# A change to a kernel

A Trainium2 kernel in raw Bass. Each change is traced through the code before it is run; then its result is given, and at the end why.

## The inputs

The reference program's inputs, by name, type and shape:

~~~text
x: float32 [128, 128, 128]
adj: int32 [128, 128, 128]
L0_gnn_W: float32 [128, 128]
L0_gnn_a_1: float32 [128, 1]
L0_gnn_a_2: float32 [128, 1]
L0_gnn_a_12: float32 [128, 128]
L0_gnn_W_1: float32 [128, 128]
L0_gnn_W_2: float32 [128, 128]
L0_ffn_W1: float32 [128, 512]
L0_ffn_b1: float32 [512]
L0_ffn_Wg: float32 [512, 8]
L0_ffn_bg: float32 [8]
L0_ffn_Wd: float32 [8, 512, 128]
L0_ffn_bd: float32 [8, 128]
~~~

## The kernel

This version passes the check below. Parts that the changes do not touch are left out, as marked.

~~~python
from contextlib import ExitStack
import concourse.bass as bass
from concourse import mybir
F32 = mybir.dt.float32
I32 = mybir.dt.int32
BF16 = mybir.dt.bfloat16
F32R = mybir.dt.float32r
ALU = mybir.AluOpType
ACT = mybir.ActivationFunctionType
AX = mybir.AxisListType
QUAD = 32
P = 128
TPG = 4
RING = 4
SLOPE = 0.2
NEG = -9.0e15
OPEN = 1.0e30
EPS = 1e-5
ROW = 132
PROB, TOKEN, MEAN, RSTD = 128, 129, 130, 131
class Group:
    def __init__(self, n, ring):
        self.n, self.ring = n, ring % RING
        self.two = self.ring % 2
def slots(eng, emit, n_groups, depth, peeled):
    looped = (n_groups - peeled) // RING * RING
    for t in range(peeled):
        emit(Group(t, t))
    with eng.Fori(peeled // RING, (peeled + looped) // RING) as k:
        for j in range(RING):
            emit(Group(k * RING + j, j))
    for t in range(peeled + looped, n_groups + depth):
        emit(Group(t, t))
def back(t, by, n_groups):
    n = t.n - by
    if isinstance(n, int) and not 0 <= n < n_groups:
        return None
    return Group(n, t.ring - by)
def after(eng, sem, g, ago=0, per=1, last=None):
    n = (g.n - ago + 1) * per
    if isinstance(n, int):
        if n <= 0:
            return
        if last is not None:
            n = min(n, last * per)
    eng.wait_ge(sem, n)
def build(nc, x, adj, g_w, g_a1, g_a2, g_a12, g_w1, g_w2, f_w1, f_b1, f_wg, f_bg, f_wd, f_bd, rows, out):
    NB = x.shape[0]
    C = x.shape[2]
    HID = f_w1.shape[1]
    NE = f_wd.shape[0]
    NCH = HID // P
    NG = NB // TPG
    N = TPG * P
    TOKENS = NB * P
    REGION = TOKENS + P
    NT = TOKENS // P + NE
    NQ = NT // TPG
# ... lines 59 to 61 left out
    with ctx:
        def sb(name, shape, dt=F32):
            return ctx.enter_context(nc.sbuf_tensor(name, shape, dt))
        def sem(name):
            return ctx.enter_context(nc.semaphore(name))
# ... lines 67 to 79 left out
        wd = sb("wd", [P, NE * NCH * C])
        bd = sb("bd", [3, NE * C])
        bd_rest = sb("bd_rest", [3, NE * C])
        bd_hi, bd_mid = sb("bd_hi", [3, NE * C], BF16), sb("bd_mid", [3, NE * C], BF16)
        bd_low, bd_some = sb("bd_low", [3, NE * C], BF16), sb("bd_some", [3, NE * C], BF16)
        bd3 = sb("bd3", [3, NE * C], BF16)
        ident = sb("ident", [P, P])
        ones_row = sb("ones_row", [1, P])
        before = sb("before", [P, P], BF16)
# ... lines 89 to 106 left out
        used_spare = [0]
        xb = sb("xb", [P, RING, TPG, C])
        adjb = sb("adjb", [P, 2, TPG, P], I32)
        maskb = sb("maskb", [P, 2, TPG, P])
# ... lines 111 to 164 left out
        cx_hi, cx_lo = xT_hi, xT_lo
        cout = xb
        ctok = desti
        ps = ctx.enter_context(nc.psum_tensor("ps", [P, 8, 512], F32))
        B_TR, B_G, B_L, B_F2, B_SM, B_H, B_HID = 0, 1, 2, 3, 4, 5, 6
        B_Y = 2
# ... lines 171 to 176 left out
        def bank(b):
            return ps[:, b, :].rearrange("p (t c) -> p t c", t=TPG)
        gat_loaded, w_loaded, bd_loaded, wd_loaded = (sem(n) for n in ("gat_loaded", "w_loaded", "bd_loaded", "wd_loaded"))
        w1_parts, bd_parts = sem("w1_parts"), sem("bd_parts")
        ident_ok = sem("ident_ok")
        consts = sem("consts")
        setup_pe, setup_dve = sem("setup_pe"), sem("setup_dve")
        x_in = [sem(f"x_in{i}") for i in range(RING)]
        adj_in = [sem(f"adj_in{i}") for i in range(2)]
        names = ["stats", "var_eps", "rstd_ok", "fn_ok", "fT_ps", "fT_ok", "g_ps", "gT_ok", "f2_ps", "f2_ok", "vcol_ok",
# ... lines 187 to 191 left out
        S = {n: sem(n) for n in names}
# ... lines 193 to 200 left out
        C_ = {n: sem("c_" + n) for n in ["xn", "xT_ps", "x_hi", "x_lo", "hid_ps", "hid", "y_ps", "out", "turn", "ids"]}
        def hold(eng, *waits):
            waits = [w for w in waits if w]
            for s, n in waits:
                eng.wait_ge(s, n)
            if any(not isinstance(n, int) for _, n in waits):
                one = spare[:, used_spare[0]:used_spare[0] + 1]
                used_spare[0] += 1
                if eng.engine == mybir.EngineType.Pool:
                    nc.gpsimd.tensor_tensor(one, half[0:1, 0:1], half[0:1, 0:1], ALU.add)
                else:
                    nc.vector.memset(one, 0.0)
        def plain(eng, wait):
            if wait:
                eng.wait_ge(*wait)
        def of(sem_, g, ago=0, per=1):
            n = (g.n - ago + 1) * per
            return None if isinstance(n, int) and n <= 0 else (sem_, n)
        def landed(sem_, g, per, ago=0):
            if isinstance(g.n, int):
                n = ((g.n - g.two) // 2 + 1 - ago // 2) * 16 * per
                return (sem_, n) if n > 0 else None
            return (sem_, (g.n + (2 - g.two - ago)) * (8 * per))
        block = ctx.enter_context(nc.Block())
        x_g = x.rearrange("(g t) n c -> g n t c", t=TPG)
        adj_g = adj.rearrange("(g t) n m -> g n t m", t=TPG)
        out_rows = out.rearrange("b n c -> (b n) c")
        N_LOADS = 14
        def pad(eng, experts):
            eng.wait_ge(pads_ready, 1)
            for e in experts:
                r = eng.value_load(next_row[0:1, e:e + 1], min_val=0, max_val=NE * REGION - P)
                eng.dma_start(rows[bass.ds(r, P), :], padrow[:]).then_inc(pads_sent, 16)
        def scratch_full(eng):
            for s in sent:
                eng.wait_ge(s, 16 * TPG * NG // 2)
            eng.wait_ge(pads_sent, 16 * NE)
            eng.wait_ge(pad0_sent, 16)
            eng.wait_ge(row_tab_ok, 1)
        @block.sync
        def _(sp):
            def load_weights(n):
                if n == 0:
                    for dst, src in ((w_sb[:], g_w), (a12_sb[:], g_a12), (a_sb[:, 0:1], g_a1), (a_sb[:, 1:2], g_a2),
                                     (w2v[:, 0:C], g_w2), (bg[0:1, :], f_bg.rearrange("(o e) -> o e", o=1))):
                        sp.dma_start(dst, src, allow_slow_non_contiguous=True).then_inc(gat_loaded, 16)
                if n == 1:
                    sp.wait_ge(consts, 26)
                    for dst, src in ((w1g[:], g_w1), (w1f[:], f_w1), (b1f[:], f_b1.rearrange("(h p) -> p h", p=P)),
                                     (wg[:, :, 0:NE], f_wg.rearrange("(h p) e -> p h e", p=P))):
                        sp.dma_start(dst, src, allow_slow_non_contiguous=True).then_inc(w_loaded, 16)
                if n == 3:
                    for k in range(3):
                        sp.dma_start(bd[k:k + 1, :], f_bd.rearrange("(o e) c -> o (e c)", o=1)).then_inc(bd_loaded, 16)
                    sp.dma_start(wd[:].rearrange("p (e h c) -> p e h c", e=NE, h=NCH),
                                 f_wd.rearrange("e (h p) c -> p e h c", p=P)).then_inc(wd_loaded, 16)
            def load(t):
                g = back(t, 0, NG)
                if g is None:
                    return
                after(sp, S["elu_pos"], g, RING)
                sp.dma_start(xb[:, g.ring], x_g[g.n] if isinstance(g.n, int) else
                             x_g[bass.ds(g.n, 1)].rearrange("o n t c -> (o n) t c")).then_inc(x_in[g.ring], 16)
                if isinstance(g.n, int) and g.n == 0:
                    load_weights(0)
                after(sp, S["mask_ok"], g, 2)
                sp.dma_start(adjb[:, g.two], adj_g[g.n] if isinstance(g.n, int) else
                             adj_g[bass.ds(g.n, 1)].rearrange("o n t c -> (o n) t c")).then_inc(adj_in[g.two], 16)
                if isinstance(g.n, int) and g.n > 0:
                    load_weights(g.n)
            slots(sp, load, NG, 0, PEEL1)
            pad(sp, range(0, NE, 2))
            scratch_full(sp)
            def load_rows(t):
                q = back(t, 0, NQ)
                if q is None:
                    return
                after(sp, C_["out"], q, RING)
                for b in range(TPG // 2 if isinstance(q.n, int) and q.n < RING else TPG):
                    r = sp.value_load(row_tab[0:1, bass.ds(q.n * TPG + b, 1)], min_val=0, max_val=NE * REGION)
                    sp.dma_start(crow[:, q.ring, b, :], rows[bass.ds(r, P), :]).then_inc(rows_in[q.ring], 16)
            slots(sp, load_rows, NQ, 0, PEEL2)
            for i in range(2):
                sp.wait_ge(out_sent[i], 16 * TPG * NQ // 2)
        @block.gpsimd
        def _(pool):
            nc.gpsimd.memset(ident[:], 0.0).then_inc(ident_ok, 1)
            pool.wait_ge(ident_ok, 1)
            nc.gpsimd.affine_select(out=ident[:], in_=ident[:], compare_op=ALU.not_equal, fill=1.0, base=0,
                                    pattern=[[-1, P]], channel_multiplier=1).then_inc(ident_ok, 1)
            nc.gpsimd.memset(before[:], 0.0).then_inc(consts, 1)
            nc.gpsimd.memset(ones_bf[:], 1.0).then_inc(consts, 1)
            nc.gpsimd.memset(ones_row[:], 1.0).then_inc(consts, 1)
            nc.gpsimd.memset(half[:], -0.5).then_inc(consts, 1)
            nc.gpsimd.memset(upto[:], 1.0).then_inc(consts, 1)
            nc.gpsimd.memset(padrow[:], 0.0).then_inc(consts, 1)
            nc.gpsimd.iota(first_i[:], pattern=[[-1, NE]], base=NE, channel_multiplier=0).then_inc(consts, 1)
            nc.gpsimd.iota(carry_i[:], pattern=[[REGION, NE]], base=0, channel_multiplier=0).then_inc(consts, 1)
            nc.gpsimd.iota(part_i[:], pattern=[[0, 1]], base=0, channel_multiplier=1).then_inc(consts, 1)
            nc.gpsimd.iota(tile_i[:], pattern=[[1, NT]], base=0, channel_multiplier=0).then_inc(consts, 1)
            nc.gpsimd.iota(tok_i[:], pattern=[[P, TPG]], base=0, channel_multiplier=1).then_inc(consts, 1)
            nc.gpsimd.memset(wg[:], 0.0).then_inc(consts, 1)
            nc.gpsimd.memset(pick[:], 0.0).then_inc(consts, 1)
            pool.wait_ge(consts, 13)
            nc.gpsimd.affine_select(out=before[:], in_=before[:], compare_op=ALU.is_ge, fill=1.0, base=0,
                                    pattern=[[-1, P]], channel_multiplier=1).then_inc(consts, 1)
            nc.gpsimd.affine_select(out=upto[:], in_=upto[:], compare_op=ALU.is_ge, fill=0.0, base=0,
                                    pattern=[[1, NE], [-1, NE]], channel_multiplier=0).then_inc(consts, 1)
# ... lines 309 to 322 left out
            def power(t, by, stats, var_eps, ve_, var_of, out_of, done, used):
                g = back(t, by, NG)
                if g is None:
                    return
                hold(pool, of(S[stats], g))
                nc.gpsimd.tensor_scalar(ve_[:, g.two], var_of(g), EPS, None, ALU.add).then_inc(S[var_eps], 1)
                hold(pool, of(S[var_eps], g), of(S[used], g, 2))
                nc.gpsimd.tensor_tensor(out_of(g), ve_[:, g.two], half[:], ALU.pow).then_inc(S[done], 1)
            def add(t):
                g = back(t, 4, NG)
                if g is None:
                    return
                after(pool, S["elu_pos"], g)
                after(pool, S["elu_neg"], g)
                plain(pool, landed(sent[g.two], g, TPG, RING))
                nc.gpsimd.tensor_tensor(rowb[:, g.ring, :, 0:C], ex[:, g.two], rr[:, g.two],
                                        ALU.add).then_inc(S["x2_ok"], 1)
            def number(t):
                g = back(t, 6, NG)
                if g is None:
                    return
                hold(pool, of(S["x2_ok"], g), of(S["tok_next"], g, 1))
                nc.gpsimd.tensor_copy(rowb[:, g.ring, :, TOKEN].bitcast(I32), tok[:]).then_inc(S["tok_ok"], 1)
                hold(pool, of(S["tok_ok"], g))
                nc.gpsimd.tensor_scalar(tok[:], tok[:], float(N), None, ALU.add).then_inc(S["tok_next"], 1)
            def send(t, tiles):
                g = back(t, 7, NG)
                if g is None:
                    return
                if tiles[0] == 0:
                    hold(pool, of(S["desti_ok"], g), of(S["prob_ok"], g), of(S["rstd2_ok"], g),
                         of(S["tok_ok"], g), landed(sent[g.two], g, TPG, 2))
                for b in tiles:
                    nc.gpsimd.indirect_dma_start(
                        rows[:, :], bass.IndirectOffsetOnAxis(desti[:, g.ring, b:b + 1], 0), rowb[:, g.ring, b, :], None,
                        bounds_check=NE * REGION - 1, oob_is_err=False).then_inc(sent[g.two], 16)
            def slot(t):
                send(t, (0, 1))
                add(t)
                send(t, (2, 3))
                power(t, 4, "stats2", "var_eps2", ve2, lambda g: rowb[:, g.ring, :, RSTD],
                      lambda g: rowb[:, g.ring, :, RSTD], "rstd2_ok", "xn_ok")
                power(t, 0, "stats", "var_eps", ve, lambda g: mv[:, g.two, :, 1],
                      lambda g: rstd[:, g.two], "rstd_ok", "fn_ok")
                number(t)
            slots(pool, slot, NG, DEPTH1, PEEL1)
            def send_out(t):
# ... lines 370 to 375 left out
                nc.gpsimd.tensor_tensor(turn[:, q.ring:q.ring + 1], half[0:1, 0:1], half[0:1, 0:1],
                                        ALU.add).then_inc(C_["turn"], 1)
                for b in range(TPG):
                    nc.gpsimd.indirect_dma_start(
                        out_rows[:, :],
                        bass.IndirectOffsetOnAxis(ctok[:, q.ring, b:b + 1], 0),
                        cout[:, q.ring, b, :], None,
                        bounds_check=TOKENS - 1, oob_is_err=False).then_inc(out_sent[q.two], 16)
            slots(pool, send_out, NQ, DEPTH2, PEEL2)
        @block.tensor
        def _(pe):
            pe.wait_ge(ident_ok, 2)
            pe.wait_ge(gat_loaded, 16 * 6)
            nc.tensor.transpose(ps[:, 0, 0:P], w_sb[:], ident[:])
            nc.tensor.transpose(ps[:, 0, P:2 * P], a12_sb[:], ident[:]).then_inc(setup_pe, 1)
            pe.wait_ge(consts, 26)
            pe.wait_ge(setup_dve, 2)
# ... lines 393 to 398 left out
            def t_fT(t):
                g = back(t, 1, NG)
                if g is None:
                    return
                after(pe, S["fn_ok"], g)
                after(pe, S["leaky_ok"], g, 2)
                for b in range(TPG):
                    m = nc.tensor.transpose(bank(B_L)[:, b, :], fn[:, g.two, b, :], ident[:])
                m.then_inc(S["fT_ps"], 1)
            def t_g(t):
                g = back(t, 1, NG)
                if g is None:
                    return
                after(pe, S["fT_ok"], g)
                after(pe, S["gT_ok"], g, 1)
                after(pe, S["gS_ok"], g, 5)
                nc.tensor.matmul(ps[:, B_G, :], pair[:], fT[:, g.ring], start=True, stop=True).then_inc(S["g_ps"], 1)
            def t_f2(t):
                g = back(t, 2, NG)
                if g is None:
                    return
                after(pe, S["f2_ok"], g, 1)
                after(pe, S["pos_ok"], g, 5)
                after(pe, S["carried"], g, 5)
                for b in range(TPG):
                    m = nc.tensor.matmul(ps_f2[:, b, :] if b < F2_IN else ps_f2b[:, 0, :],
                                         fT[:, g.ring, b * P:(b + 1) * P], w2v[:], start=True, stop=True)
                m.then_inc(S["f2_ps"], 1)
            def t_lg(t):
                g = back(t, 2, NG)
                if g is None:
                    return
                after(pe, S["gT_ok"], g)
                after(pe, S["fT_ok"], g, -1, last=NG)
                after(pe, S["leaky_ok"], g, 1)
                for b in range(TPG):
                    m = nc.tensor.matmul(bank(B_L)[:, b, :], gT[:, g.two, b * P:(b + 1) * P],
                                         fT[:, g.ring, b * P:(b + 1) * P], start=True, stop=True)
                m.then_inc(S["lg_ps"], 1)
            def t_pT(t):
                g = back(t, 3, NG)
                if g is None:
                    return
                after(pe, S["probs_n"], g)
                after(pe, S["xT_ok"], g, 2)
                after(pe, S["xlo_ok"], g, 2)
                for b in range(TPG):
                    m = nc.tensor.transpose(bank(B_TR)[:, b, :], pr[:, g.two, b, :], ident[:])
                m.then_inc(S["pT_ps"], 1)
            def t_hout(t):
                g = back(t, 3, NG)
                if g is None:
                    return
                if isinstance(g.n, int) and g.n == 0:
                    pe.wait_ge(w_loaded, 16 * 4)
                after(pe, S["pT_ok"], g)
# ... lines 455 to 462 left out
            def t_xT(t):
                g = back(t, 5, NG)
                if g is None:
                    return
                after(pe, S["xn_ok"], g)
                after(pe, S["pT_ok"], g, -1, last=NG)
                for b in range(TPG):
                    m = nc.tensor.transpose(bank(B_TR)[:, b, :], xn2[:, g.two, b, :], ident[:])
                m.then_inc(S["xT_ps"], 1)
            def hidden(h, hi, lo):
                acc, w_hi, w_lo = ps[:, B_HID + h % 2, :], w1_hi[:, h * P:(h + 1) * P], w1_lo[:, h * P:(h + 1) * P]
                nc.tensor.matmul(acc, w_hi, hi, start=True, stop=False)
                nc.tensor.matmul(acc, w_lo, hi, start=False, stop=False)
                return nc.tensor.matmul(acc, w_hi, lo, start=False, stop=True)
            def t_hid(t, chunks):
                g = back(t, 5, NG)
                if g is None:
                    return
                if isinstance(g.n, int) and g.n == 0:
                    pe.wait_ge(w1_parts, 2)
                after(pe, S["xT_ok"], g)
                after(pe, S["xlo_ok"], g)
                for h in chunks:
                    n = g.n * NCH + h - 1
                    if not (isinstance(n, int) and n <= 0):
                        pe.wait_ge(S["hid_ok"], n)
                    hidden(h, xT_hi[:, g.two], xT_lo[:, g.two]).then_inc(S["hid_ps"], 1)
            def t_gcol(t):
                g = back(t, 6, NG)
                if g is None:
                    return
                after(pe, S["hid_ok"], g, 0, NCH)
                after(pe, S["gT_ok"], g, -4, last=NG)
                after(pe, S["gS_ok"], g, 1)
                for h in range(NCH):
                    m = nc.tensor.matmul(ps[QUAD * h:QUAD * (h + 1), B_G, :], wg[:, h, :], hT[:, g.two, h, :],
                                         start=True, stop=True)
                m.then_inc(S["gcol_ps"], 1)
            def t_gate(t):
                g = back(t, 6, NG)
                if g is None:
                    return
                after(pe, S["gS_ok"], g)
                after(pe, S["pos_ok"], g, 1)
                after(pe, S["carried"], g, 1)
                after(pe, S["f2_ok"], g, -4, last=NG)
                for b in range(TPG):
                    m = nc.tensor.matmul(ps_gate[:, b, :], gS[:, g.two, b * P:(b + 1) * P], pick[:],
                                         start=True, stop=True)
                m.then_inc(S["gate_ps"], 1)
            def t_rank(t):
                g = back(t, 6, NG)
                if g is None:
                    return
                after(pe, S["hot_ok"], g)
                for b in range(TPG):
                    nc.tensor.matmul(ps_rank[:, b, :], before[:], hot[:, g.two, b, :], start=True, stop=(b == 0))
                    for a in range(b):
                        nc.tensor.matmul(ps_rank[:, b, :], ones_bf[:], hot[:, g.two, a, :], start=False,
                                         stop=(a == b - 1))
                for b in range(TPG):
                    m = nc.tensor.matmul(ps_tot, ones_bf[:], hot[:, g.two, b, :], start=(b == 0), stop=(b == TPG - 1))
                m.then_inc(S["rank_ps"], 1)
            def slot(t):
                t_gcol(t)
                t_xT(t)
                t_fT(t)
                t_f2(t)
                t_lg(t)
                t_pT(t)
                t_hid(t, (0,))
                t_gate(t)
                t_hid(t, (1,))
                t_g(t)
                t_hid(t, (2, 3))
                t_hout(t)
                t_rank(t)
            slots(pe, slot, NG, DEPTH1, PEEL1)
            pe.wait_ge(wd_tab_ok, 1)
            pe.wait_ge(wd_loaded, 16)
            pe.wait_ge(bd_parts, 7)
            def c_xT(t):
                q = back(t, 1, NQ)
                if q is None:
                    return
                after(pe, C_["xn"], q)
                after(pe, C_["x_lo"], q, 1)
                for b in range(TPG):
                    m = nc.tensor.transpose(bank(B_TR)[:, b, :], cxn[:, q.two, b, :], ident[:])
                m.then_inc(C_["xT_ps"], 1)
            def c_hid(t, h):
                q = back(t, 2, NQ)
                if q is None:
                    return
                after(pe, C_["x_hi"], q)
                after(pe, C_["x_lo"], q)
                n = q.n * NCH + h - 1
                if not (isinstance(n, int) and n <= 0):
                    pe.wait_ge(C_["hid"], n)
                hidden(h, cx_hi[:, q.two], cx_lo[:, q.two]).then_inc(C_["hid_ps"], 1)
            def c_experts(t):
                q = back(t, 3, NQ)
                if q is None:
                    return
                return nc.values_load_multi_w_load_instructions(
                    wd_tab[0:1, bass.ds(q.n * TPG, TPG)], [mybir.EngineType.PE], min_val=0, max_val=NE - 1)[1]
            def c_y(t, experts, b):
                q = back(t, 3, NQ)
                if q is None:
                    return
                w = experts[b]
                after(pe, C_["hid"], q, 0, NCH)
                after(pe, C_["out"], q, 2)
                nc.tensor.matmul(bank(B_Y + q.two)[:, b, :], ones_bf[0:3, :], bd3[:, bass.ds(w * C, C)],
                                 start=True, stop=False)
                for h in range(NCH):
                    m = nc.tensor.matmul(bank(B_Y + q.two)[:, b, :], chT[:, q.two, h, b * P:(b + 1) * P],
                                         wd[:, bass.ds(w * (NCH * C) + h * C, C)], start=False,
                                         stop=(h == NCH - 1))
                m.then_inc(C_["y_ps"], 1)
            def slot_c(t):
                experts = c_experts(t)
                c_hid(t, 0)
                c_y(t, experts, 0)
                c_hid(t, 1)
                c_y(t, experts, 1)
                c_xT(t)
                c_hid(t, 2)
                c_y(t, experts, 2)
                c_hid(t, 3)
                c_y(t, experts, 3)
            slots(pe, slot_c, NQ, DEPTH2, PEEL2)
        @block.scalar
        def _(act):
            act.wait_ge(setup_dve, 7)
            def a_fT(t):
                g = back(t, 1, NG)
                if g is None:
                    return
                after(act, S["fT_ps"], g)
                after(act, S["hout_ps"], g, RING)
                nc.scalar.copy(fT[:, g.ring], ps[:, B_L, :]).then_inc(S["fT_ok"], 1)
            def a_gT(t):
                g = back(t, 1, NG)
                if g is None:
                    return
                after(act, S["g_ps"], g)
                after(act, S["lg_ps"], g, 2)
                nc.scalar.activation(gT[:, g.two], ps[:, B_G, :], ACT.Identity, bias=uv[:, 0:1]).then_inc(S["gT_ok"], 1)
            def a_mask(t):
                g = back(t, 1, NG)
                if g is None:
                    return
                plain(act, landed(adj_in[g.two], g, 1))
                after(act, S["masked"], g, 2)
                nc.scalar.activation(maskb[:, g.two], adjb[:, g.two], ACT.Copy, bias=-OPEN,
                                     scale=2.0 * OPEN).then_inc(S["mask_ok"], 1)
            def a_pT(t):
                g = back(t, 3, NG)
                if g is None:
                    return
                after(act, S["pT_ps"], g)
                after(act, S["hout_ps"], g, 2)
                nc.scalar.copy(pT[:, g.two], ps[:, B_TR, :]).then_inc(S["pT_ok"], 1)
            def a_gS(t):
                g = back(t, 6, NG)
                if g is None:
                    return
                after(act, S["gcol_ps"], g)
                after(act, S["gate_ps"], g, 2)
                nc.scalar.copy(gS[:, g.two], ps[:, B_G, :]).then_inc(S["gS_ok"], 1)
            def a_relu(t):
                g = back(t, 2, NG)
                if g is None:
                    return
                after(act, S["lg_ps"], g)
                after(act, S["vcol_ok"], g)
                after(act, S["leaky_ok"], g, 2)
                for b in range(TPG):
                    m = nc.scalar.activation(relu[:, g.two, b, :], bank(B_L)[:, b, :], ACT.Relu,
                                             bias=vcol[:, g.two, b:b + 1], scale=1.0 - SLOPE)
                m.then_inc(S["relu_ok"], 1)
            def a_exp(t):
                g = back(t, 3, NG)
                if g is None:
                    return
                after(act, S["nmax_ok"], g)
                after(act, S["pT_ps"], g, 2)
                after(act, S["rsum_ok"], g, 2)
                for b in range(TPG):
                    nc.scalar.activation(pr[:, g.two, b, :], lg[:, g.two, b, :], ACT.Exp, bias=nmax[:, g.two, b:b + 1],
                                         accum_out=psumr[:, g.two, b:b + 1]).then_inc(S["probs"], 1)
            def a_expm(t):
                g = back(t, 4, NG)
                if g is None:
                    return
                after(act, S["hout_ps"], g)
                after(act, S["x2_ok"], g, 2)
                nc.scalar.activation(ex[:, g.two], bank(B_H), ACT.Exp).then_inc(S["expm"], 1)
            def a_xT(t):
                g = back(t, 5, NG)
                if g is None:
                    return
                after(act, S["xT_ps"], g)
                after(act, S["hid_ps"], g, 2, NCH)
                nc.scalar.copy(xT_hi[:, g.two], ps[:, B_TR, :]).then_inc(S["xT_ok"], 1)
            def a_gelu(t, chunks):
                g = back(t, 5, NG)
                if g is None:
                    return
                after(act, S["gcol_ps"], g, 2)
                for h in chunks:
                    act.wait_ge(S["hid_ps"], g.n * NCH + (h + 1))
                    nc.scalar.activation(hT[:, g.two, h, :], ps[:, B_HID + h % 2, :], ACT.Gelu,
                                         bias=b1f[:, h:h + 1]).then_inc(S["hid_ok"], 1)
            def a_gate(t):
                g = back(t, 7, NG)
                if g is None:
                    return
                after(act, S["gd_ok"], g)
                after(act, S["gs_ok"], g, 2)
                nc.scalar.activation(ge[:, g.two], gd[:, g.two], ACT.Exp).then_inc(S["gate_exp"], 1)
# ... lines 685 to 701 left out
            for q in range(RING):
                for b in range(TPG // 2, TPG):
                    r = act.value_load(row_tab[0:1, q * TPG + b:q * TPG + b + 1], min_val=0, max_val=NE * REGION)
                    act.dma_start(crow[:, q, b, :], rows[bass.ds(r, P), :]).then_inc(rows_in[q], 16)
            def c_hi(t):
                q = back(t, 1, NQ)
                if q is None:
                    return
                after(act, C_["xT_ps"], q)
                after(act, C_["x_lo"], q, 2)
                after(act, C_["hid_ps"], q, 2, NCH)
                nc.scalar.copy(cx_hi[:, q.two], ps[:, B_TR, :]).then_inc(C_["x_hi"], 1)
            def c_gelu(t, chunks):
                q = back(t, 2, NQ)
                if q is None:
                    return
                after(act, C_["y_ps"], q, 2, TPG)
                for h in chunks:
                    act.wait_ge(C_["hid_ps"], q.n * NCH + (h + 1))
                    nc.scalar.activation(chT[:, q.two, h, :], ps[:, B_HID + h % 2, :], ACT.Gelu,
                                         bias=b1f[:, h:h + 1]).then_inc(C_["hid"], 1)
            def slot_c(t):
                c_gelu(t, (0, 1))
                c_hi(t)
                c_gelu(t, (2, 3))
            slots(act, slot_c, NQ, DEPTH2, PEEL2)
        @block.vector
        def _(dve):
            V = nc.vector
            def weights():
                dve.wait_ge(setup_pe, 1)
                V.tensor_copy(wT[:], ps[:, 0, 0:P]).then_inc(setup_dve, 1)
                V.tensor_copy(a12T[:], ps[:, 0, P:2 * P]).then_inc(setup_dve, 1)
                dve.wait_ge(setup_pe, 2)
                V.tensor_copy(a12wT[:], ps[:, 1, 0:C]).then_inc(setup_dve, 1)
                V.tensor_copy(uv[:], ps[:, 1, 256:258]).then_inc(setup_dve, 1)
                V.tensor_copy(w2v[:, C:C + 1], ps[:, 1, 257:258]).then_inc(setup_dve, 1)
                V.tensor_copy(bg[:], ps[:, 1, 320:320 + NE]).then_inc(setup_dve, 1)
                dve.wait_ge(setup_pe, 3)
                V.tensor_copy(pair[:], ps[:, 2, 0:C]).then_inc(setup_dve, 1)
                dve.wait_ge(setup_dve, 7)
            def split_w1():
                dve.wait_ge(w_loaded, 16 * 4)
                V.tensor_copy(w1_hi[:], w1f[:]).then_inc(w1_parts, 1)
                dve.wait_ge(w1_parts, 1)
                V.tensor_tensor(w1_lo[:], w1f[:], w1_hi[:].bitcast(F32), ALU.subtract).then_inc(w1_parts, 1)
            def split_bias():
                dve.wait_ge(ident_ok, 2)
                dve.wait_ge(bd_loaded, 16 * 3)
                V.tensor_copy(bd_hi[:], bd[:]).then_inc(bd_parts, 1)
                dve.wait_ge(bd_parts, 1)
                V.tensor_tensor(bd_rest[:], bd[:], bd_hi[:], ALU.subtract).then_inc(bd_parts, 1)
                V.tensor_scalar(bd_some[:], bd_hi[:], ident[0:3, 0:1], None, ALU.mult).then_inc(bd_parts, 1)
                dve.wait_ge(bd_parts, 2)
                V.tensor_copy(bd_mid[:], bd_rest[:]).then_inc(bd_parts, 1)
                dve.wait_ge(bd_parts, 4)
                V.tensor_tensor(bd_low[:], bd_rest[:], bd_mid[:], ALU.subtract).then_inc(bd_parts, 1)
                V.scalar_tensor_tensor(bd_some[:], bd_mid[:], ident[0:3, 1:2], bd_some[:], ALU.mult,
                                       ALU.add).then_inc(bd_parts, 1)
                dve.wait_ge(bd_parts, 6)
                V.scalar_tensor_tensor(bd3[:], bd_low[:], ident[0:3, 2:3], bd_some[:], ALU.mult,
                                       ALU.add).then_inc(bd_parts, 1)
            def x_ready(g):
                if isinstance(g.n, int):
                    dve.wait_ge(x_in[g.ring], 16 * (g.n // RING + 1))
                else:
                    dve.wait_ge(x_in[g.ring], (g.n + (RING - g.ring)) * (16 // RING))
            def d_stats(t):
                g = back(t, 0, NG)
                if g is None:
                    return
                x_ready(g)
                after(dve, S["var_eps"], g, 2)
                for b in range(TPG):
                    m = V.bn_stats(bn[:, g.two, b, :], xb[:, g.ring, b, :])
                m.then_inc(S["bn_ok"], 1)
            def d_aggr(t):
                g = back(t, 0, NG)
                if g is None:
                    return
                hold(dve, of(S["bn_ok"], g))
                for b in range(TPG):
                    m = V.bn_aggr(mv[:, g.two, b, :], bn[:, g.two, b, :])
                m.then_inc(S["stats"], 1)
            def d_norm(t):
                g = back(t, 1, NG)
                if g is None:
                    return
                after(dve, S["rstd_ok"], g)
                after(dve, S["fT_ps"], g, 2)
                for b in range(TPG):
                    m = V.tensor_scalar(fn[:, g.two, b, :], xb[:, g.ring, b, :], mv[:, g.two, b, 0:1],
                                        rstd[:, g.two, b:b + 1], ALU.subtract, ALU.mult)
                m.then_inc(S["fn_ok"], 1)
            def d_v(t):
                g = back(t, 2, NG)
                if g is None:
                    return
                after(dve, S["f2_ps"], g)
                after(dve, S["relu_ok"], g, 2)
                V.tensor_scalar(vcol[:, g.two, 0:F2_IN], ps_f2[:, :, C], 1.0 - SLOPE, None, ALU.mult)
                V.tensor_scalar(vcol[:, g.two, F2_IN:TPG], ps_f2b[:, :, C], 1.0 - SLOPE, None,
                                ALU.mult).then_inc(S["vcol_ok"], 1)
            def d_f2(t):
                g = back(t, 2, NG)
                if g is None:
                    return
                after(dve, S["f2_ps"], g)
                after(dve, S["hout_ps"], g, RING)
                V.tensor_copy(f2[:, g.ring, 0:F2_IN], ps_f2[:, :, 0:C])
                V.tensor_copy(f2[:, g.ring, F2_IN:TPG], ps_f2b[:, :, 0:C]).then_inc(S["f2_ok"], 1)
            def d_leaky(t):
                g = back(t, 2, NG)
                if g is None:
                    return
                after(dve, S["relu_ok"], g)
                after(dve, S["probs"], g, 2, TPG)
                V.scalar_tensor_tensor(lg[:, g.two], bank(B_L), SLOPE, relu[:, g.two], ALU.mult,
                                       ALU.add).then_inc(S["leaky_ok"], 1)
            def d_mask(t):
                g = back(t, 2, NG)
                if g is None:
                    return
                after(dve, S["leaky_ok"], g)
                after(dve, S["mask_ok"], g)
                V.scalar_tensor_tensor(lg[:, g.two], maskb[:, g.two], NEG, lg[:, g.two], ALU.max,
                                       ALU.min).then_inc(S["masked"], 1)
            def d_max(t):
                g = back(t, 2, NG)
                if g is None:
                    return
                after(dve, S["masked"], g)
                after(dve, S["probs"], g, 2, TPG)
                V.tensor_reduce(nmax[:, g.two], lg[:, g.two], AX.X, ALU.max, negate=True).then_inc(S["nmax_ok"], 1)
            def d_probs(t):
                g = back(t, 3, NG)
                if g is None:
                    return
                after(dve, S["probs"], g, 0, TPG)
                V.reciprocal(rsum[:, g.two], psumr[:, g.two]).then_inc(S["rsum_ok"], 1)
            def d_probs_n(t):
                g = back(t, 3, NG)
                if g is None:
                    return
                after(dve, S["rsum_ok"], g)
                V.tensor_tensor(pr[:, g.two], pr[:, g.two], rsum[:, g.two].unsqueeze(2).to_broadcast([P, TPG, P]),
                                ALU.mult).then_inc(S["probs_n"], 1)
            def d_elu(t):
                g = back(t, 4, NG)
                if g is None:
                    return
                after(dve, S["hout_ps"], g)
                after(dve, S["x2_ok"], g, 2)
                after(dve, S["expm"], g)
                V.scalar_tensor_tensor(rr[:, g.two], bank(B_H), 0.0, xb[:, g.ring], ALU.max,
                                       ALU.add).then_inc(S["elu_pos"], 1)
                V.tensor_scalar(ex[:, g.two], ex[:, g.two], 1.0, -1.0, ALU.min, ALU.add).then_inc(S["elu_neg"], 1)
            def d_stats2(t):
                g = back(t, 4, NG)
                if g is None:
                    return
                after(dve, S["x2_ok"], g)
                for b in range(TPG):
                    m = V.bn_stats(bn2[:, g.two, b, :], rowb[:, g.ring, b, 0:C])
                m.then_inc(S["bn2_ok"], 1)
            def d_aggr2(t):
                g = back(t, 4, NG)
                if g is None:
                    return
                hold(dve, of(S["bn2_ok"], g), of(S["var_eps2"], g, 2))
                for b in range(TPG):
                    m = V.bn_aggr(rowb[:, g.ring, b, MEAN:MEAN + 2], bn2[:, g.two, b, :])
                m.then_inc(S["stats2"], 1)
            def d_norm2(t):
                g = back(t, 5, NG)
                if g is None:
                    return
                after(dve, S["rstd2_ok"], g)
                after(dve, S["xT_ps"], g, 2)
                for b in range(TPG):
                    m = V.tensor_scalar(xn2[:, g.two, b, :], rowb[:, g.ring, b, 0:C], rowb[:, g.ring, b, MEAN:MEAN + 1],
                                        rowb[:, g.ring, b, RSTD:RSTD + 1], ALU.subtract, ALU.mult)
                m.then_inc(S["xn_ok"], 1)
            def d_xlo(t):
                g = back(t, 5, NG)
                if g is None:
                    return
                after(dve, S["xT_ok"], g)
                after(dve, S["hid_ps"], g, 2, NCH)
                V.tensor_tensor(xT_lo[:, g.two], ps[:, B_TR, :], xT_hi[:, g.two].bitcast(F32),
                                ALU.subtract).then_inc(S["xlo_ok"], 1)
            def wide(v):
                return v.unsqueeze(2).to_broadcast([P, TPG, NE])
            def d_gate(t, k):
# ... lines 896 to 898 left out
                if k == 0:
                    after(dve, S["gate_ps"], g)
                    V.tensor_tensor(gl[:, g.two], ps_gate, bg[:].unsqueeze(1).to_broadcast([P, TPG, NE]),
                                    ALU.add).then_inc(S["gl_ok"], 1)
                if k == 1:
                    after(dve, S["gl_ok"], g)
                    V.tensor_reduce(gmx[:, g.two], gl[:, g.two], AX.X, ALU.max).then_inc(S["gmx_ok"], 1)
                if k == 2:
                    after(dve, S["gmx_ok"], g)
                    after(dve, S["gate_exp"], g, 2)
                    V.tensor_tensor(gd[:, g.two], gl[:, g.two], wide(gmx[:, g.two]), ALU.subtract).then_inc(S["gd_ok"], 1)
                    V.tensor_tensor(hit[:, g.two], gl[:, g.two], wide(gmx[:, g.two]), ALU.is_equal).then_inc(S["hit0"], 1)
                if k == 3:
                    after(dve, S["hit0"], g)
                    V.tensor_tensor(hit[:, g.two], hit[:, g.two], first[:].unsqueeze(1).to_broadcast([P, TPG, NE]),
                                    ALU.mult).then_inc(S["hit1"], 1)
                if k == 4:
                    after(dve, S["hit1"], g)
                    V.tensor_reduce(hmx[:, g.two], hit[:, g.two], AX.X, ALU.max).then_inc(S["hmx_ok"], 1)
                if k == 5:
                    after(dve, S["hmx_ok"], g)
                    after(dve, S["rank_ps"], g, 2)
                    V.tensor_tensor(hot[:, g.two], hit[:, g.two], wide(hmx[:, g.two]),
                                    ALU.is_equal).then_inc(S["hot_ok"], 1)
            def d_prob(t, k):
                g = back(t, 7, NG)
                if g is None:
                    return
                if k == 0:
                    after(dve, S["gate_exp"], g)
                    V.tensor_reduce(gs[:, g.two], ge[:, g.two], AX.X, ALU.add).then_inc(S["gs_ok"], 1)
                if k == 1:
                    after(dve, S["gs_ok"], g)
                    V.reciprocal(rowb[:, g.ring, :, PROB], gs[:, g.two]).then_inc(S["prob_ok"], 1)
            def d_route(t, k):
                g = back(t, 7, NG)
                if g is None:
                    return
                if k == 0:
                    after(dve, S["rank_ps"], g)
                    after(dve, S["carried"], g, 1)
                    V.tensor_tensor(pos[:, g.two], ps_rank, carry[:].unsqueeze(1).to_broadcast([P, TPG, NE]),
                                    ALU.add).then_inc(S["pos_ok"], 1)
                if k == 1:
                    after(dve, S["pos_ok"], g)
                    V.tensor_tensor(carry[:], ps_tot, carry[:], ALU.add).then_inc(S["carried"], 1)
                    V.tensor_tensor(pos2[:, g.two], pos[:, g.two], hot[:, g.two], ALU.mult).then_inc(S["pos_hot"], 1)
                if k == 2:
                    after(dve, S["pos_hot"], g)
                    V.tensor_reduce(dest[:, g.two], pos2[:, g.two], AX.X, ALU.add).then_inc(S["dest_ok"], 1)
                if k == 3:
                    after(dve, S["dest_ok"], g)
                    V.tensor_copy(desti[:, g.ring], dest[:, g.two]).then_inc(S["desti_ok"], 1)
            def slot(t):
                filling = isinstance(t.n, int) and t.n < RING
                if filling:
                    d_stats(t)
                    d_aggr(t)
                    (weights, lambda: None, split_w1, split_bias)[t.n]()
                d_norm2(t)
                d_route(t, 0)
                d_prob(t, 0)
                d_route(t, 1)
                d_norm(t)
                d_route(t, 2)
                d_prob(t, 1)
                d_route(t, 3)
                d_elu(t)
                d_v(t)
                d_probs(t)
                d_probs_n(t)
                d_xlo(t)
                d_f2(t)
                d_stats2(t)
                d_leaky(t)
                d_aggr2(t)
                if not filling:
                    d_stats(t)
                d_mask(t)
                if not filling:
                    d_aggr(t)
                d_gate(t, 0)
                d_gate(t, 1)
                d_max(t)
                d_gate(t, 2)
                d_gate(t, 3)
                d_gate(t, 4)
                d_gate(t, 5)
            slots(dve, slot, NG, DEPTH1, PEEL1)
            done = [0]
            def step(ins):
                done[0] += 1
                ins.then_inc(tab, 1)
                dve.wait_ge(tab, done[0])
            dve.wait_ge(S["carried"], NG)
            V.tensor_copy(next_row[:], carry[:]).then_inc(pads_ready, 1)
            step(V.tensor_tensor(cnt[:], carry[:], region0[:], ALU.subtract))
            step(V.tensor_scalar(cnti[:], cnt[:], float(P - 1), None, ALU.add))
            step(V.tensor_scalar(cntj[:], cnti[:], 7, None, ALU.arith_shift_right))
            step(V.tensor_copy(ntile[:], cntj[:]))
            step(V.tensor_tensor(upn[:], upto[:], ntile[:].unsqueeze(1).to_broadcast([P, NE, NE]), ALU.mult))
            step(V.tensor_reduce(incl[:], upn[:], AX.X, ALU.add))
            step(V.tensor_scalar(gain[:], ntile[:], -float(P), float(REGION), ALU.mult, ALU.add))
            step(V.tensor_tensor(past[:], tile_no[0:1].unsqueeze(2).to_broadcast([1, NT, NE]),
                                 incl[0:1].unsqueeze(1).to_broadcast([1, NT, NE]), ALU.is_ge))
            step(V.tensor_tensor(past2[:], past[:], gain[0:1].unsqueeze(1).to_broadcast([1, NT, NE]), ALU.mult))
            step(V.tensor_reduce(tst[:], past2[:], AX.X, ALU.add))
            step(V.scalar_tensor_tensor(trow[:], tile_no[0:1], float(P), tst[:], ALU.mult, ALU.add))
            V.tensor_scalar(row_tab[:], trow[:], float(NE * REGION), None, ALU.min).then_inc(row_tab_ok, 1)
            step(V.tensor_reduce(tex[:], past[:], AX.X, ALU.add))
            V.tensor_scalar(wd_tab[:], tex[:], float(NE - 1), None, ALU.min).then_inc(wd_tab_ok, 1)
            def c_norm(t):
                q = back(t, 1, NQ)
                if q is None:
                    return
                if isinstance(q.n, int):
                    dve.wait_ge(rows_in[q.ring], 16 * TPG * (q.n // RING + 1))
                else:
                    dve.wait_ge(rows_in[q.ring], (q.n + (RING - q.ring)) * (16 * TPG // RING))
                after(dve, C_["xT_ps"], q, 2)
                for b in range(TPG):
                    m = V.tensor_scalar(cxn[:, q.two, b, :], crow[:, q.ring, b, 0:C], crow[:, q.ring, b, MEAN:MEAN + 1],
                                        crow[:, q.ring, b, RSTD:RSTD + 1], ALU.subtract, ALU.mult)
                m.then_inc(C_["xn"], 1)
            def c_lo(t):
                q = back(t, 1, NQ)
                if q is None:
                    return
                after(dve, C_["xT_ps"], q)
                after(dve, C_["x_hi"], q)
                after(dve, C_["hid_ps"], q, 2, NCH)
                V.tensor_tensor(cx_lo[:, q.two], ps[:, B_TR, :], cx_hi[:, q.two].bitcast(F32),
                                ALU.subtract).then_inc(C_["x_lo"], 1)
            def c_out(t):
                q = back(t, 3, NQ)
                if q is None:
                    return
                plain(dve, landed(out_sent[q.two], q, TPG, RING))
                plain(dve, of(C_["turn"], q, RING))
                V.tensor_copy(ctok[:, q.ring], crow[:, q.ring, :, TOKEN].bitcast(I32)).then_inc(C_["ids"], 1)
                after(dve, C_["y_ps"], q, 0, TPG)
                for b in range(TPG):
                    m = V.scalar_tensor_tensor(cout[:, q.ring, b, :], bank(B_Y + q.two)[:, b, :],
                                               crow[:, q.ring, b, PROB:PROB + 1], crow[:, q.ring, b, 0:C],
                                               ALU.mult, ALU.add)
                m.then_inc(C_["out"], 1)
            def slot_c(t):
                c_norm(t)
                c_lo(t)
                c_out(t)
            slots(dve, slot_c, NQ, DEPTH2, PEEL2)
INPUTS = ["x", "adj", "L0_gnn_W", "L0_gnn_a_1", "L0_gnn_a_2", "L0_gnn_a_12", "L0_gnn_W_1", "L0_gnn_W_2",
          "L0_ffn_W1", "L0_ffn_b1", "L0_ffn_Wg", "L0_ffn_bg", "L0_ffn_Wd", "L0_ffn_bd"]
def kernel(**inputs):
    import numpy as np
    import concourse.bacc as bacc
    from concourse.bass_utils import run_bass_kernel_spmd
    nc = bacc.Bacc("TRN2", target_bir_lowering=False, num_devices=1)
    arrays, args = {}, []
    for name in INPUTS:
        a = np.ascontiguousarray(inputs[name])
        arrays[name] = a
        args.append(nc.dram_tensor(name, a.shape, mybir.dt.from_np(a.dtype), kind="ExternalInput").ap())
    nb, n, _ = inputs["x"].shape
    ne = inputs["L0_ffn_Wd"].shape[0]
    rows = nc.dram_tensor("rows", (ne * (nb * n + P) + P, ROW), F32).ap()
    out = nc.dram_tensor("out", inputs["x"].shape, F32, kind="ExternalOutput").ap()
    build(nc, *args, rows, out)
    return run_bass_kernel_spmd(nc, [arrays], core_ids=[0]).results[0]["out"]
~~~

## The check

Each version is built for the chip and then run in the instruction-level simulator with its race detector on. The run must end, and the outputs must be finite and agree with the reference within bounds. A version can fail by a data race, a semaphore race, a deadlock, NaN or inf, wrong values, a read of memory that it has not written, or a refusal by the build. The simulator fills memory that was never written with NaN and refuses most reads of bytes that still belong to an earlier tile.

## Change 1, to the kernel above

~~~diff
--- before.py
+++ after.py
@@ -259,10 +259,15 @@
                 if g is None:
                     return
                 after(sp, S["elu_pos"], g, RING)
-                sp.dma_start(xb[:, g.ring], x_g[g.n] if isinstance(g.n, int) else
-                             x_g[bass.ds(g.n, 1)].rearrange("o n t c -> (o n) t c")).then_inc(x_in[g.ring], 16)
+                if not isinstance(g.n, int):
+                    sp.dma_start(xb[:, g.ring], x_g[bass.ds(g.n, 1)].rearrange("o n t c -> (o n) t c")
+                                 ).then_inc(x_in[g.ring], 16)
+                elif g.n != 3:
+                    sp.dma_start(xb[:, g.ring], x_g[g.n]).then_inc(x_in[g.ring], 16)
                 if isinstance(g.n, int) and g.n == 0:
                     load_weights(0)
+                if isinstance(g.n, int) and g.n == 2:
+                    sp.dma_start(xb[:, 3], x_g[3]).then_inc(x_in[3], 16)
                 after(sp, S["mask_ok"], g, 2)
                 sp.dma_start(adjb[:, g.two], adj_g[g.n] if isinstance(g.n, int) else
                              adj_g[bass.ds(g.n, 1)].rearrange("o n t c -> (o n) t c")).then_inc(adj_in[g.two], 16)
@@ -540,7 +545,6 @@
             slots(pe, slot, NG, DEPTH1, PEEL1)
             pe.wait_ge(wd_tab_ok, 1)
             pe.wait_ge(wd_loaded, 16)
-            pe.wait_ge(bd_parts, 7)
             def c_xT(t):
                 q = back(t, 1, NQ)
                 if q is None:
@@ -571,6 +575,8 @@
                 if q is None:
                     return
                 w = experts[b]
+                if isinstance(q.n, int) and q.n == 0:
+                    pe.wait_ge(bd_parts, 7)
                 after(pe, C_["hid"], q, 0, NCH)
                 after(pe, C_["out"], q, 2)
                 nc.tensor.matmul(bank(B_Y + q.two)[:, b, :], ones_bf[0:3, :], bd3[:, bass.ds(w * C, C)],
@@ -745,22 +751,6 @@
                 V.tensor_copy(w1_hi[:], w1f[:]).then_inc(w1_parts, 1)
                 dve.wait_ge(w1_parts, 1)
                 V.tensor_tensor(w1_lo[:], w1f[:], w1_hi[:].bitcast(F32), ALU.subtract).then_inc(w1_parts, 1)
-            def split_bias():
-                dve.wait_ge(ident_ok, 2)
-                dve.wait_ge(bd_loaded, 16 * 3)
-                V.tensor_copy(bd_hi[:], bd[:]).then_inc(bd_parts, 1)
-                dve.wait_ge(bd_parts, 1)
-                V.tensor_tensor(bd_rest[:], bd[:], bd_hi[:], ALU.subtract).then_inc(bd_parts, 1)
-                V.tensor_scalar(bd_some[:], bd_hi[:], ident[0:3, 0:1], None, ALU.mult).then_inc(bd_parts, 1)
-                dve.wait_ge(bd_parts, 2)
-                V.tensor_copy(bd_mid[:], bd_rest[:]).then_inc(bd_parts, 1)
-                dve.wait_ge(bd_parts, 4)
-                V.tensor_tensor(bd_low[:], bd_rest[:], bd_mid[:], ALU.subtract).then_inc(bd_parts, 1)
-                V.scalar_tensor_tensor(bd_some[:], bd_mid[:], ident[0:3, 1:2], bd_some[:], ALU.mult,
-                                       ALU.add).then_inc(bd_parts, 1)
-                dve.wait_ge(bd_parts, 6)
-                V.scalar_tensor_tensor(bd3[:], bd_low[:], ident[0:3, 2:3], bd_some[:], ALU.mult,
-                                       ALU.add).then_inc(bd_parts, 1)
             def x_ready(g):
                 if isinstance(g.n, int):
                     dve.wait_ge(x_in[g.ring], 16 * (g.n // RING + 1))
@@ -954,7 +944,10 @@
                 if filling:
                     d_stats(t)
                     d_aggr(t)
-                    (weights, lambda: None, split_w1, split_bias)[t.n]()
+                    if t.n == 0:
+                        weights()
+                    if t.n == 2:
+                        split_w1()
                 d_norm2(t)
                 d_route(t, 0)
                 d_prob(t, 0)
@@ -1007,6 +1000,24 @@
             V.tensor_scalar(row_tab[:], trow[:], float(NE * REGION), None, ALU.min).then_inc(row_tab_ok, 1)
             step(V.tensor_reduce(tex[:], past[:], AX.X, ALU.add))
             V.tensor_scalar(wd_tab[:], tex[:], float(NE - 1), None, ALU.min).then_inc(wd_tab_ok, 1)
+            def split_bias_high():
+                dve.wait_ge(ident_ok, 2)
+                dve.wait_ge(bd_loaded, 16 * 3)
+                V.tensor_copy(bd_hi[:], bd[:]).then_inc(bd_parts, 1)
+                dve.wait_ge(bd_parts, 1)
+                V.tensor_tensor(bd_rest[:], bd[:], bd_hi[:], ALU.subtract).then_inc(bd_parts, 1)
+                V.tensor_scalar(bd_some[:], bd_hi[:], ident[0:3, 0:1], None, ALU.mult).then_inc(bd_parts, 1)
+                dve.wait_ge(bd_parts, 2)
+                V.tensor_copy(bd_mid[:], bd_rest[:]).then_inc(bd_parts, 1)
+            def split_bias_low():
+                dve.wait_ge(bd_parts, 4)
+                V.tensor_tensor(bd_low[:], bd_rest[:], bd_mid[:], ALU.subtract).then_inc(bd_parts, 1)
+                V.scalar_tensor_tensor(bd_some[:], bd_mid[:], ident[0:3, 1:2], bd_some[:], ALU.mult,
+                                       ALU.add).then_inc(bd_parts, 1)
+                dve.wait_ge(bd_parts, 6)
+                V.scalar_tensor_tensor(bd3[:], bd_low[:], ident[0:3, 2:3], bd_some[:], ALU.mult,
+                                       ALU.add).then_inc(bd_parts, 1)
+            split_bias_high()
             def c_norm(t):
                 q = back(t, 1, NQ)
                 if q is None:
@@ -1045,6 +1056,8 @@
             def slot_c(t):
                 c_norm(t)
                 c_lo(t)
+                if isinstance(t.n, int) and t.n == 1:
+                    split_bias_low()
                 c_out(t)
             slots(dve, slot_c, NQ, DEPTH2, PEEL2)
 INPUTS = ["x", "adj", "L0_gnn_W", "L0_gnn_a_1", "L0_gnn_a_2", "L0_gnn_a_12", "L0_gnn_W_1", "L0_gnn_W_2",
~~~

### Trace

1. Hunks in order.
 - SP `load`: the x load for group 3 leaves its own trip and is issued in trip 2, before that trip's `mask_ok` wait. It touches `xb[:, 3]` and `x_in[3]`.
 - PE: `pe.wait_ge(bd_parts, 7)` leaves the point before the second phase.
 - PE `c_y`: the same wait appears for q.n == 0, ahead of the read of `bd3`.
 - DVE: `split_bias` is deleted from the early helpers.
 - DVE `slot`: the dispatch keeps `weights` at t=0 and `split_w1` at t=2. Slot 3 has no helper.
 - DVE after the tables: `split_bias_high` and `split_bias_low` are defined, and the high half is called. They touch `bd`, `bd_hi`, `bd_rest`, `bd_some`, `bd_mid`, `bd_low`, `bd3`, `ident` and `bd_parts`.
 - DVE `slot_c`: the low half is called at t=1, between `c_lo` and `c_out`.

2. x loads by hand. Trip 0: `after(sp, S["elu_pos"], g, RING)` gives n = 0-4+1 = -3, so no wait, then x0 into ring 0, +16 on `x_in[0]`. Trip 1: x1. Trip 2: `elif g.n != 3` holds, x2 into ring 2, then `sp.dma_start(xb[:, 3], x_g[3]).then_inc(x_in[3], 16)`. Trip 3: the wait count would be 3-4+1 = 0, which returns at once, and the branch issues nothing. Group 3 is loaded once, and the old load had no `elu_pos` wait to lose.

3. Are group 3 and its branches really traced with integers? The value of PEEL1 is left out. DVE's `filling` test calls `weights()` only for integer t.n below RING, and the loop start `peeled // RING` implies a peel in multiples of 4. The passing kernel must run `weights`, so at least one integer slot exists, hence at least four. Trips 2 and 3 are integer trips. A looped trip takes the first branch, with the same expression as before.

4. Does `x_in[3]` see two loads mixed? Group 3's reader waits 16*(3//4+1) = 16. The next increment is x7, issued after `elu_pos` >= 7-4+1 = 4. That fourth `elu_pos` increment comes from DVE's `d_elu` on group 3, which follows DVE's wait for 16 and its `d_stats`, `d_norm` and `d_elu` reads of slot 3. x7 then brings the count to 32, and its reader waits 16*(1+1) = 32. A full 16 per load is required, as the Trainium skill demands for DMA completion (its page on DMA: Bandwidth & Descriptors), and two loads never share the semaphore in flight.

5. Does the early x3 write land on bytes still in use? `xb` is its own `sb` allocation, [P, 4, TPG, C], and index 3 is disjoint from 0, 1 and 2. The later alias `cout = xb` is written only in the second phase. Some buffer definitions are left out, so an unseen view of `xb` cannot be ruled out, though the printed allocation names none.

6. Can SP block differently? Trip 2 next waits `mask_ok` >= 2-2+1 = 1, which needs adjacency 0 and ACT's `a_mask` at t=1. ACT needs `setup_dve` 7, hence PE's `consts` 26 and `gat_loaded` 96. Those loads were issued in trip 0. Trip 1's `consts` wait depends on Pool and is unmoved. Trip 3 waits `mask_ok` 2, loads adjacency 3 and then calls `load_weights(3)`: three `bd` loads and `wd`. The new DMA is a nonblocking extra before these waits. No cycle arises.

7. Waits that go with the deleted early split: DVE `ident_ok` 2, `bd_loaded` 48 and the internal `bd_parts` waits. Does other DVE work lean on them? `weights` waits `setup_pe` 2 before its later copies, and PE raises that after `pe.wait_ge(consts, 26)`, so the constants are ordered for DVE that way. `ident` is read on DVE only by the bias split in the printed lines. `bd` is also read only there. `split_w1` keeps its own `w_loaded` 64. Nothing printed is exposed.

8. The moved high half, counted: `bd_loaded` 48 orders all three rows of `bd`; `ident_ok` 2 orders `ident`. `bd_hi` raises 1, wait 1; `bd_rest` raises 2, `bd_some` raises 3; wait 2. Could `bd_some` supply the 2 before `bd_rest` is done? The PSUM page of the Trainium skill calls the VectorE queue strict FIFO, and both increments are attached to instructions of that queue. `bd_rest` comes first and supplies 2. `bd_mid` raises 4.

9. The low half: wait 4 covers `bd_mid` and the earlier `bd_some`, `bd_rest`. `bd_low` raises 5; the in-place `bd_some` raises 6; wait 6 covers both inputs; `bd3` raises 7. Between the halves stand `c_norm` and `c_lo` of q=0, which write `cxn` and `cx_lo`, none of the bias buffers. Those buffers have separate `sb` names. Operand shapes, bf16 casts and start partition 0 are as in the deleted text, so the two SBUF inputs start in one quadrant.

10. Reader of `bd3`: first at `slot_c` t=3, `back(3, 3)` gives q.n = 0. ACT unconditionally loads the upper half of the first RING row groups, while SP loads only half for integer q.n < RING; complete counts of 16*TPG on `rows_in` require those to be peeled, so t=3 is an integer trip. `pe.wait_ge(bd_parts, 7)` stands before the matmul for b=0. Later b and later q follow it on PE's own stream, so the absence of a wait there leaves the order intact. Total increments are 7, so the threshold cannot be met early.

11. Deadlock in the second phase? DVE at t=1: `c_norm(0)` needs rows and raises `xn` 1. PE at t=1: `c_hid` and `c_y` return None, and `c_xT(0)` needs `xn` 1 and raises `xT_ps` 1. ACT `c_hi(0)` raises `x_hi` 1. DVE `c_lo(0)` raises `x_lo` 1, then the low half needs only DVE's own work. PE at t=2: `c_hid(0, h)` waits `x_hi`, `x_lo`, plus gelu counts. PE at t=3 starts with `c_hid(1, 0)`, which needs `x_hi` 2, `x_lo` 2, then waits 7. DVE reaches `c_lo(1)` at t=2, after the low half at t=1. `c_out(0)` is at t=3, needing `y_ps` 4, after PE's wait is already satisfiable. The chain is acyclic.

12. Did the removed PE wait protect PSUM before the phase? Its 7 came from DVE slot 3 and said nothing of the last groups. `c_xT(0)` writes B_TR after `xn` 1, and that DVE instruction follows every `d_xlo`, which had waited for ACT's `xT_ok`. Banks 2 and 3 are first written in `c_y` behind `wd_tab_ok` and `hid` 4. `wd_loaded` 16 stays for `wd`. Closed.

13. Left-out parts (`d_gate` head, `send_out` head, part of `slot` setup on other engines, `t_hout` tail) hold no changed line. No tensor is added, so space does not grow.

14. Weighing: no fault followed. The riskiest new access is PE's read of `bd3` now that the split ends inside the second phase; the `c_y` line `pe.wait_ge(bd_parts, 7)` closes it, with DVE's t=1 call preceding it without a cycle. Remaining doubt is an unseen alias of `xb` slot 3 or the bias buffers. The forecast is a pass.

Verdict before the run: it passes the check (chance of passing: 91 in 100).

### Result

The version passed the check.

## Why change 1 passed

A near version deadlocked:

~~~text
DeadlockException: Deadlock detected!
simulate(): machine quiescent with 14 timeline(s) still parked — deadlock:
  Core 0: DVE waits for PE, PE waits for DVE.
  The program has branches, so an instruction said to be still to come may never run.
  Core 0: DVE is stuck at I-9509 (EventSemaphore, just before kernel.py:1040): c_xT_ps (Sem190) is 0 and must be >= 1. PE I-3617 (Matmult, kernel.py:556) would add 1, but comes 4 instructions after I-3613, where PE is stuck; 13 more instructions would add to it.
  Core 0: PE is stuck 
~~~

From that version to this one:

~~~diff
--- before.py
+++ after.py
@@ -546,5 +546,4 @@
             pe.wait_ge(wd_tab_ok, 1)
             pe.wait_ge(wd_loaded, 16)
-            pe.wait_ge(bd_parts, 7)
             def c_xT(t):
                 q = back(t, 1, NQ)
@@ -577,4 +576,6 @@
                     return
                 w = experts[b]
+                if isinstance(q.n, int) and q.n == 0:
+                    pe.wait_ge(bd_parts, 7)
                 after(pe, C_["hid"], q, 0, NCH)
                 after(pe, C_["out"], q, 2)
~~~

The riskiest place is where the bias split is cut in two. DVE runs the low half, which raises `bd_parts` from 4 to 7, only in `slot_c` at t=1, after `c_lo(t)`. For q=0, `c_lo` first executes `after(dve, C_["xT_ps"], q)`, a wait for 1. PE must issue `c_xT` for q=0 before the split can finish, so PE may not demand 7 before that.

In the near version `pe.wait_ge(bd_parts, 7)` stood ahead of the whole second phase. DVE has then raised only 4. The message shows DVE at `c_xT_ps` 0, needing 1, and PE's I-3617, which would add it, 4 instructions after the stuck I-3613. The text breaks off before naming PE's semaphore; likely it is `bd_parts` at 4, because moving that wait is the whole difference.

Here the wait stands in `c_y` under `q.n == 0`, first reached at t=3. PE has by then issued `c_xT` for q=0 and q=1, and DVE needs nothing later from PE to reach 7. It still precedes the first read of `bd3`. The rule comes from the code: a wait placed before a producer's own prerequisite closes a cycle. The message confirms it for the near version. The moved x3 load is safe separately: its former `elu_pos` count was 0.

The trace in hindsight. Step 11 decided it, by walking DVE and PE through t=1 to t=3; steps 8 to 10 supply the counts 4 and 7 and the reader's wait.

Small errors change nothing. Step 10, "Later b and later q follow it ... the absence of a wait there": the condition tests only q.n, so all four b of q=0 carry the wait; only later q lack it. Step 11, "PE at t=3 starts with `c_hid(1, 0)`": `c_experts(3)` comes first, behind `wd_tab_ok`. Step 12, "Banks 2 and 3 ... `hid` 4": bank 3 belongs to q=1 and needs 8.

Steps 3 and 10 infer the unprinted PEEL1 and PEEL2. The pass settles, for the simulator, the doubt about unseen aliases in steps 5 and 14; a chip was not run.

To carry over. When a producer's last step moves into a software pipeline, list what its engine waits for before reaching it, and check that the consumer engine issues whatever part of that depends on it, directly or through other engines, ahead of its own wait for the product, while still waiting before the first read.
